# Finer square-sum pipeline, earlier tile turns, a split index load, and GpSimd helping with the last tile's regroup and sums

A Trainium2 kernel in raw Bass, reviewed for correctness before it was run.

## The reference

~~~python
import numpy as np
import jax
import jax.numpy as jnp
def _softmax(x, axis=-1):
    return jax.nn.softmax(x, axis=axis)
def _gelu(x):
    return jax.nn.gelu(x, approximate=True)
def _silu(x):
    return jax.nn.silu(x)
def _sigmoid(x):
    return jax.nn.sigmoid(x)
def _layernorm(x, axis=-1, eps=1e-05):
    m = jnp.mean(x, axis=axis, keepdims=True)
    v = jnp.var(x, axis=axis, keepdims=True)
    return (x - m) / jnp.sqrt(v + eps)
def _scatter_add(tgt, idx, src, axis=0):
    return tgt.at[idx].add(src)
def _segment_sum(src, seg, n):
    return jax.ops.segment_sum(src, seg, n)
kernel_name = 'mk_rec_standalone_d1_rec_r8_e2d238'
def setup_inputs(seed: int=0):
    np.random.seed(seed)
    _w = jnp.asarray
    def _rec_inputs():
        import jax
        import jax.numpy as jnp
        _rk = jax.random.key(seed)
        r_inputs = jnp.stack([jax.random.randint(jax.random.fold_in(jax.random.fold_in(_rk, 1), 0), (2048,), 0, 99999, jnp.int32), jax.random.randint(jax.random.fold_in(jax.random.fold_in(_rk, 1), 1), (2048,), 0, 12499, jnp.int32), jax.random.randint(jax.random.fold_in(jax.random.fold_in(_rk, 1), 2), (2048,), 4, 99997, jnp.int32), jax.random.randint(jax.random.fold_in(jax.random.fold_in(_rk, 1), 3), (2048,), 2, 99997, jnp.int32), jax.random.randint(jax.random.fold_in(jax.random.fold_in(_rk, 1), 4), (2048,), 1, 99988, jnp.int32), jax.random.randint(jax.random.fold_in(jax.random.fold_in(_rk, 1), 5), (2048,), 1, 99996, jnp.int32), jax.random.randint(jax.random.fold_in(jax.random.fold_in(_rk, 1), 6), (2048,), 12, 99997, jnp.int32), jax.random.randint(jax.random.fold_in(jax.random.fold_in(_rk, 1), 7), (2048,), 17, 99995, jnp.int32), jax.random.randint(jax.random.fold_in(jax.random.fold_in(_rk, 1), 8), (2048,), 0, 99998, jnp.int32), jax.random.randint(jax.random.fold_in(jax.random.fold_in(_rk, 1), 9), (2048,), 0, 99998, jnp.int32), jax.random.randint(jax.random.fold_in(jax.random.fold_in(_rk, 1), 10), (2048,), 3, 99993, jnp.int32), jax.random.randint(jax.random.fold_in(jax.random.fold_in(_rk, 1), 11), (2048,), 0, 99993, jnp.int32), jax.random.randint(jax.random.fold_in(jax.random.fold_in(_rk, 1), 12), (2048,), 1, 99988, jnp.int32), jax.random.randint(jax.random.fold_in(jax.random.fold_in(_rk, 1), 13), (2048,), 0, 99997, jnp.int32), jax.random.randint(jax.random.fold_in(jax.random.fold_in(_rk, 1), 14), (2048,), 3, 99993, jnp.int32), jax.random.randint(jax.random.fold_in(jax.random.fold_in(_rk, 1), 15), (2048,), 10, 99994, jnp.int32), jax.random.randint(jax.random.fold_in(jax.random.fold_in(_rk, 1), 16), (2048,), 10, 99998, jnp.int32), jax.random.randint(jax.random.fold_in(jax.random.fold_in(_rk, 1), 17), (2048,), 18, 99979, jnp.int32), jax.random.randint(jax.random.fold_in(jax.random.fold_in(_rk, 1), 18), (2048,), 1, 99996, jnp.int32), jax.random.randint(jax.random.fold_in(jax.random.fold_in(_rk, 1), 19), (2048,), 6, 99987, jnp.int32), jax.random.randint(jax.random.fold_in(jax.random.fold_in(_rk, 1), 20), (2048,), 6, 12500, jnp.int32), jax.random.randint(jax.random.fold_in(jax.random.fold_in(_rk, 1), 21), (2048,), 2, 12500, jnp.int32), jax.random.randint(jax.random.fold_in(jax.random.fold_in(_rk, 1), 22), (2048,), 7, 12498, jnp.int32), jax.random.randint(jax.random.fold_in(jax.random.fold_in(_rk, 1), 23), (2048,), 2, 99999, jnp.int32), jax.random.randint(jax.random.fold_in(jax.random.fold_in(_rk, 1), 24), (2048,), 29, 99990, jnp.int32), jax.random.randint(jax.random.fold_in(jax.random.fold_in(_rk, 1), 25), (2048,), 10, 99986, jnp.int32)], axis=1)
        return r_inputs
    r_inputs = _rec_inputs()
    def _L0_rec_setup():
        import jax, jax.numpy as jnp
        import numpy as np
        N_FEAT = 26
        VOCAB = 12500
        EMBED = 64
        OUT = 256
        BATCH = 2048
        key = jax.random.key(seed)
        ks = jax.random.split(key, 9)
        inputs = jax.random.randint(ks[0], (BATCH, N_FEAT), 0, VOCAB)
        tables = jax.random.normal(ks[1], (N_FEAT, VOCAB, EMBED), dtype=jnp.float32) * 0.05
        lin_w = jax.random.normal(ks[2], (N_FEAT * EMBED, OUT), dtype=jnp.float32) * 0.02
        lin_b = jnp.zeros((OUT,), dtype=jnp.float32)
        inner_w = jax.random.normal(ks[3], (OUT, N_FEAT), dtype=jnp.float32)
        w1 = jax.random.normal(ks[4], (OUT * 2, 32), dtype=jnp.float32) * 0.05
        b1 = jnp.zeros((32,), dtype=jnp.float32)
        w2 = jax.random.normal(ks[5], (32, 1), dtype=jnp.float32) * 0.1
        b2 = jnp.zeros((1,), dtype=jnp.float32)
        return {'inputs': inputs, 'tables': tables, 'lin_w': lin_w, 'lin_b': lin_b, 'inner_w': inner_w, 'w1': w1, 'b1': b1, 'w2': w2, 'b2': b2}
    _L0_rec_all = _L0_rec_setup()
    _L0_rec_in = {k: v for k, v in _L0_rec_all.items() if k in ('tables', 'lin_w', 'lin_b', 'inner_w', 'w1', 'b1', 'w2', 'b2')}
    del _L0_rec_all
    return {'r_inputs': r_inputs, 'L0_rec_tables': _L0_rec_in['tables'], 'L0_rec_lin_w': _L0_rec_in['lin_w'], 'L0_rec_lin_b': _L0_rec_in['lin_b'], 'L0_rec_inner_w': _L0_rec_in['inner_w'], 'L0_rec_w1': _L0_rec_in['w1'], 'L0_rec_b1': _L0_rec_in['b1'], 'L0_rec_w2': _L0_rec_in['w2'], 'L0_rec_b2': _L0_rec_in['b2']}
def reference(r_inputs, L0_rec_tables, L0_rec_lin_w, L0_rec_lin_b, L0_rec_inner_w, L0_rec_w1, L0_rec_b1, L0_rec_w2, L0_rec_b2):
    import jax
    import jax.numpy as jnp
    def _L0_rec_ref(inputs, tables, lin_w, lin_b, inner_w, w1, b1, w2, b2):
        import jax, jax.numpy as jnp
        import numpy as np
        N_FEAT = 26
        VOCAB = 12500
        EMBED = 64
        OUT = 256
        BATCH = 2048
        B = inputs.shape[0]
        emb = tables[jnp.arange(N_FEAT)[None, :], inputs]
        flat = emb.reshape(B, N_FEAT * EMBED)
        lz = flat @ lin_w + lin_b
        delta = jnp.einsum('bfe,of->boe', emb, inner_w)
        lp = jnp.sqrt(jnp.sum(delta * delta, axis=-1))
        prod_out = jnp.concatenate([lz, lp], axis=1)
        h = jax.nn.relu(prod_out @ w1 + b1)
        return jax.nn.sigmoid(h @ w2 + b2)
    y = _L0_rec_ref(r_inputs, L0_rec_tables, L0_rec_lin_w, L0_rec_lin_b, L0_rec_inner_w, L0_rec_w1, L0_rec_b1, L0_rec_w2, L0_rec_b2)
    return y
_drawn_inputs = setup_inputs
def setup_inputs(seed=0):
    import zlib
    import numpy as np
    out = dict(_drawn_inputs(seed))
    spreads = {'L0_rec_lin_b': (0.0, 2.0), 'L0_rec_b1': (0.0, 2.0)}
    factors = {'L0_rec_tables': 26.32, 'L0_rec_lin_w': 64.0, 'L0_rec_w1': 36.2, 'L0_rec_inner_w': 8.0}
    for name, (base, spread) in spreads.items():
        noise = np.random.default_rng([zlib.crc32(name.encode()), seed]).standard_normal(out[name].shape)
        drawn = base * np.exp(spread * noise) if base else spread * noise
        out[name] = jnp.asarray(drawn.astype(out[name].dtype))
    for name, factor in factors.items():
        out[name] = (out[name] * factor).astype(out[name].dtype)
    return out
~~~

## The kernel before

This version passed the check below.

~~~python
import concourse.bass as bass
from concourse import mybir
from contextlib import ExitStack
def product_network_kernel(
    nc: bass.Bass,
    r_inputs: bass.AP,
    tables: bass.AP,
    lin_w: bass.AP,
    lin_b: bass.AP,
    inner_w: bass.AP,
    w1: bass.AP,
    b1: bass.AP,
    w2: bass.AP,
    b2: bass.AP,
    out: bass.AP,
):
    fp32 = mybir.dt.float32
    fp32r = mybir.dt.float32r
    i32 = mybir.dt.int32
    u32 = mybir.dt.uint32
    ALU = mybir.AluOpType
    ACT = mybir.ActivationFunctionType
    AX_X = mybir.AxisListType.X
    B, F = r_inputs.shape
    _, V, E = tables.shape
    O = inner_w.shape[0]
    HID = w1.shape[1]
    P = 128
    TILES = B // P
    Q = 4
    EG = E // Q
    R = F * Q
    PARTS = 4
    K = PARTS * F
    OH = O // P
    BANK = 512
    GRP = BANK // P
    GRPS = EG // GRP
    STEP_COLS = 2 * BANK
    STEP_E = 2 * GRP
    CHUNKS = 4
    CH_STEPS = E // 2 // STEP_E
    STEPS = CHUNKS * CH_STEPS
    CH_COLS = CH_STEPS * STEP_COLS
    LAST = TILES // 2 - 1
    GATHER = 16 * F
    REGROUP = 16 * PARTS
    TURN_AT = 12
    ROOT_AT = 4
    LP_AT = 6
    Y_AT = 10
    table_rows = tables.rearrange("f v e -> (f v) e")
    idx_dram = r_inputs.rearrange("(p t) f -> p (t f)", p=P)
    out_dram = out.rearrange("(p t) o -> p (t o)", p=P)
    lin_dram = lin_w.rearrange("(r g) o -> r g o", g=EG)
    ctx = ExitStack()
    with ctx:
        def sb(name, shape, dt=fp32):
            return ctx.enter_context(nc.sbuf_tensor(name, shape, dt))
        def sem(name):
            return ctx.enter_context(nc.semaphore(name))
        idx_raw = sb("idx_raw", [P, TILES * F], i32)
        idx_lim = sb("idx_lim", [P, TILES * F])
        idx_neg = sb("idx_neg", [P, TILES * F])
        idx_row = sb("idx_row", [P, TILES, F], u32)
        feat_row = sb("feat_row", [P, TILES * F], i32)
        idx_stage = sb("idx_stage", [P, 2, F], u32)
        emb = [sb(f"emb{s}", [P, F, E]) for s in range(2)]
        emb_hi = [sb(f"emb_hi{s}", [R, EG, P], fp32r) for s in range(2)]
        emb_lo = [sb(f"emb_lo{s}", [R, EG, P], fp32r) for s in range(2)]
        emb_parts = [sb(f"emb_parts{s}", [K, E, P], fp32r) for s in range(2)]
        squares = sb("squares", [P, CHUNKS, CH_COLS])
        part_sum = sb("part_sum", [P, CHUNKS, P])
        sq_sum = sb("sq_sum", [P, OH, P])
        lp = sb("lp", [P, 2, OH, P])
        hid = sb("hid", [HID + 1, 2, P])
        y_all = sb("y_all", [P, TILES])
        y_sig = sb("y_sig", [P, TILES])
        ident = sb("ident", [P, P])
        inner_sb = sb("inner_sb", [P, OH, F])
        inner_parts = sb("inner_parts", [P, OH, PARTS, F])
        innerT = sb("innerT", [K, OH, P], fp32r)
        lin_sb = squares[0:R, 0, :].rearrange("r (g o) -> r g o", o=O)
        linT = sb("linT", [P, 2, 2, OH, R])
        fold_hi = sb("fold_hi", [R, EG, HID], fp32r)
        fold_lo = sb("fold_lo", [R, EG, HID], fp32r)
        w1_sb = sb("w1_sb", [P, 2 * OH, HID])
        lin_b_sb = sb("lin_b_sb", [P, OH])
        b1_sb = sb("b1_sb", [HID, 1])
        hid_bias = sb("hid_bias", [HID, 1])
        w2_sb = sb("w2_sb", [HID + 1, 1])
        delta = [ctx.enter_context(nc.psum_tensor(f"delta{i}", [P, STEP_COLS], fp32)) for i in range(2)]
        turned = [ctx.enter_context(nc.psum_tensor(f"turned{i}", [P, BANK], fp32)) for i in range(2)]
        head = [ctx.enter_context(nc.psum_tensor(f"head{i}", [P, BANK], fp32)) for i in range(2)]
        pre_h = [head[s][0:HID, 0:P] for s in range(2)]
        y_ps = [head[s][:, P:P + 1] for s in range(2)]
        bias_ps = head[0][0:HID, 0:1]
        idx_loaded = sem("idx_loaded")
        inner_loaded = sem("inner_loaded")
        lin_loaded = sem("lin_loaded")
        small_loaded = sem("small_loaded")
        feat_ready = sem("feat_ready")
        ident_ready = sem("ident_ready")
        ident_zero = sem("ident_zero")
        idx_limited = sem("idx_limited")
        idx_based = sem("idx_based")
        rows_ready = sem("rows_ready")
        inner_high = sem("inner_high")
        inner_split = sem("inner_split")
        inner_turned = sem("inner_turned")
        innerT_ready = sem("innerT_ready")
        lin_turned = sem("lin_turned")
        linT_ready = sem("linT_ready")
        fold_done = sem("fold_done")
        fold_high = sem("fold_high")
        fold_ready = sem("fold_ready")
        bias_done = sem("bias_done")
        bias_ready = sem("bias_ready")
        ones_ready = sem("ones_ready")
        staged = sem("staged")
        gather_begun = sem("gather_begun")
        gathered = [sem(f"gathered{s}") for s in range(2)]
        tile_turned = sem("tile_turned")
        high_ready = sem("high_ready")
        low_ready = sem("low_ready")
        regrouped = [[sem(f"regrouped{s}_{q}") for q in range(Q)] for s in range(2)]
        delta_done = sem("delta_done")
        squared = sem("squared")
        chunk_summed = sem("chunk_summed")
        half_summed = sem("half_summed")
        lp_ready = sem("lp_ready")
        linear_done = sem("linear_done")
        pre_h_done = sem("pre_h_done")
        hid_ready = sem("hid_ready")
        y_done = sem("y_done")
        y_kept = sem("y_kept")
        sig_ready = sem("sig_ready")
        out_stored = sem("out_stored")
        def count(j, s, each, more):
            return j * (2 * each) + (s * each + more)
        block = ctx.enter_context(nc.Block())
        @block.sync
        def _(sp):
            sp.dma_start(idx_raw[:, :], idx_dram).then_inc(idx_loaded, 16)
            sp.dma_start(inner_sb[:, :, :], inner_w.rearrange("(p h) f -> p h f", h=OH)).then_inc(inner_loaded, 16)
            sp.dma_start(w1_sb[:, :, :].rearrange("p (c h) n -> p c h n", h=OH),
                         w1.rearrange("(c p h) n -> p c h n", p=P, h=OH)).then_inc(small_loaded, 16)
            sp.dma_start(lin_b_sb[:, :], lin_b.rearrange("(p h) -> p h", h=OH)).then_inc(small_loaded, 16)
            sp.dma_start(b1_sb[:, :], b1.rearrange("(p o) -> p o", o=1)).then_inc(small_loaded, 16)
            sp.dma_start(w2_sb[0:HID, :], w2).then_inc(small_loaded, 16)
            sp.dma_start(w2_sb[HID:HID + 1, :], b2.rearrange("(p o) -> p o", o=1)).then_inc(small_loaded, 16)
            sp.dma_start(lin_sb[:, :, :], lin_dram).then_inc(lin_loaded, 16)
            def regroup_tile(j, s, first_use):
                sp.wait_ge(low_ready, count(j, s, GRPS, GRPS))
                if not first_use:
                    sp.wait_ge(delta_done, count(j, s, STEPS, -STEPS))
                for q in range(Q):
                    for part in range(PARTS):
                        src = (emb_hi, emb_lo)[part % 2][s]
                        sp.dma_start(emb_parts[s][part * F:(part + 1) * F, q * EG:(q + 1) * EG, :].bitcast(fp32),
                                     src[q::Q, :, :].bitcast(fp32)).then_inc(regrouped[s][q], 16)
            regroup_tile(0, 0, True)
            regroup_tile(0, 1, True)
            with sp.Fori(1, TILES // 2) as j:
                regroup_tile(j, 0, False)
                regroup_tile(j, 1, False)
            sp.wait_ge(sig_ready, 1)
            sp.dma_start(out_dram, y_sig[:, :]).then_inc(out_stored, 16)
            sp.wait_ge(out_stored, 16)
        @block.gpsimd
        def _(pool):
            nc.gpsimd.iota(feat_row[:, :].rearrange("p (t f) -> p t f", f=F), [[0, TILES], [V, F]],
                           base=0, channel_multiplier=0).then_inc(feat_ready, 1)
            nc.gpsimd.memset(ident[:, :], 0.0).then_inc(ident_zero, 1)
            pool.wait_ge(ident_zero, 1)
            nc.gpsimd.affine_select(out=ident[:, :], in_=ident[:, :], compare_op=ALU.not_equal, fill=1.0,
                                    base=0, pattern=[[-1, P]], channel_multiplier=1).then_inc(ident_ready, 1)
            def gather_tile(j, s, first_use):
                pool.wait_ge(staged, count(j, s, 1, 1))
                if not first_use:
                    pool.wait_ge(tile_turned, count(j, s, GRPS, -GRPS))
                pool.sem_inc(gather_begun, 1)
                for f in range(F):
                    nc.gpsimd.indirect_dma_start(
                        emb[s][:, f, :], None, table_rows,
                        bass.IndirectOffsetOnAxis(ap=idx_stage[:, s, f:f + 1], axis=0)).then_inc(gathered[s], 16)
            gather_tile(0, 0, True)
            gather_tile(0, 1, True)
            with pool.Fori(1, TILES // 2) as j:
                gather_tile(j, 0, False)
                gather_tile(j, 1, False)
        @block.tensor
        def _(pe):
            pe.wait_ge(ident_ready, 1)
            pe.wait_ge(inner_split, 1)
            for h in range(OH):
                last = nc.tensor.transpose(turned[0][0:K, h * P:(h + 1) * P],
                                           inner_parts[:, h, :, :].rearrange("p c f -> p (c f)"), ident[:, :])
            last.then_inc(inner_turned, 1)
            pe.wait_ge(small_loaded, 16 * 5)
            for h in range(OH):
                last = nc.tensor.matmul(bias_ps, w1_sb[:, h, :], lin_b_sb[:, h:h + 1],
                                        start=(h == 0), stop=(h == OH - 1))
            last.then_inc(bias_done, 1)
            pe.wait_ge(lin_loaded, 16)
            def fold_products(i):
                pe.wait_ge(linT_ready, i + 1)
                for g in range(2):
                    for h in range(OH):
                        nc_last = nc.tensor.matmul(head[1][0:R, (2 * i + g) * HID:(2 * i + g + 1) * HID],
                                                   linT[:, i % 2, g, h, :], w1_sb[:, h, :],
                                                   start=(h == 0), stop=(h == OH - 1))
                nc_last.then_inc(fold_done, 1)
            for i in range(EG // 2):
                if i >= 2:
                    pe.wait_ge(linT_ready, i - 1)
                for g in range(2):
                    for h in range(OH):
                        c = (g * OH + h) * P
                        last = nc.tensor.transpose(delta[i % 2][:, c:c + R],
                                                   lin_sb[:, 2 * i + g, h::OH], ident[0:R, 0:R])
                last.then_inc(lin_turned, 1)
                if i >= 1:
                    fold_products(i - 1)
            fold_products(EG // 2 - 1)
            pe.wait_ge(fold_ready, 1)
            pe.wait_ge(bias_ready, 1)
            pe.wait_ge(innerT_ready, 1)
            def turn_tile(j, s):
                pe.wait_ge(gathered[s], (j + 1) * GATHER)
                for k in range(GRPS):
                    if k >= 2:
                        pe.wait_ge(low_ready, count(j, s, GRPS, k - 1))
                    for g in range(GRP):
                        last = nc.tensor.transpose(
                            turned[k % 2][0:R, g * P:(g + 1) * P],
                            emb[s][:, :, :].rearrange("p f e -> p (f e)")[:, k * GRP + g::EG], ident[:, :])
                    last.then_inc(tile_turned, 1)
            def delta_step(j, s, step, first_tile):
                chunk, e0 = step // CH_STEPS, step % CH_STEPS * STEP_E
                m, h = chunk // OH, chunk % OH
                q, first_e = divmod(m * E // 2 + e0, EG)
                if h == 0 and first_e == 0:
                    pe.wait_ge(regrouped[s][q], (j + 1) * REGROUP)
                if step >= 2 or not first_tile:
                    pe.wait_ge(squared, count(j, s, STEPS, step - 1))
                for i in range(2):
                    e = m * E // 2 + e0 + i * GRP
                    last = nc.tensor.matmul(delta[step % 2][:, i * BANK:(i + 1) * BANK], innerT[:, h, :],
                                            emb_parts[s][:, e:e + GRP, :].rearrange("k e b -> k (e b)"),
                                            start=True, stop=True)
                last.then_inc(delta_done, 1)
            def linear_part(s, g):
                for part, (w, x) in enumerate(((fold_lo, emb_lo), (fold_lo, emb_hi), (fold_hi, emb_lo),
                                               (fold_hi, emb_hi))):
                    last = nc.tensor.matmul(pre_h[s], w[:, g, :], x[s][:, g, :],
                                            start=(g == 0 and part == 0), stop=False)
                return last
            def finish_lp(j, s):
                pe.wait_ge(lp_ready, count(j, s, 1, 1))
                for h in range(OH):
                    last = nc.tensor.matmul(pre_h[s], w1_sb[:, OH + h, :], lp[:, s, h, :],
                                            start=False, stop=(h == OH - 1))
                last.then_inc(pre_h_done, 1)
            def finish_y(j, s):
                pe.wait_ge(hid_ready, count(j, s, 1, 1))
                nc.tensor.matmul(y_ps[s], hid[:, s, :], w2_sb[:, :], start=True, stop=True).then_inc(y_done, 1)
            def tile(j, s, before, after, first_use=False):
                for step in range(STEPS):
                    if before is not None and step == LP_AT:
                        finish_lp(*before)
                    if before is not None and step == Y_AT:
                        finish_y(*before)
                    if after is not None and step == TURN_AT:
                        turn_tile(*after)
                    delta_step(j, s, step, before is None)
                    if step == 0 and not first_use:
                        pe.wait_ge(y_kept, count(j, s, 1, -1))
                    last = linear_part(s, step)
                last.then_inc(linear_done, 1)
            turn_tile(0, 0)
            tile(0, 0, None, (0, 1), first_use=True)
            tile(0, 1, (0, 0), (1, 0), first_use=True)
            with pe.Fori(1, LAST) as j:
                tile(j, 0, (j - 1, 1), (j, 1))
                tile(j, 1, (j, 0), (j + 1, 0))
            tile(LAST, 0, (LAST - 1, 1), (LAST, 1))
            tile(LAST, 1, (LAST, 0), None)
            finish_lp(LAST, 1)
            finish_y(LAST, 1)
        @block.scalar
        def _(act):
            act.wait_ge(inner_turned, 1)
            nc.scalar.copy(innerT[:, :, :].rearrange("k h o -> k (h o)"),
                           turned[0][0:K, 0:OH * P]).then_inc(innerT_ready, 1)
            for i in range(EG // 2):
                act.wait_ge(lin_turned, i + 1)
                if i >= 2:
                    act.wait_ge(fold_done, i - 1)
                nc.scalar.copy(linT[:, i % 2, :, :, :].rearrange("p g h c -> p (g h) c"),
                               delta[i % 2][:, 0:2 * OH * P].rearrange("p (n c) -> p n c", c=P)[:, :, 0:R]).then_inc(linT_ready, 1)
            def keep_turned(j, s, first_use):
                if not first_use:
                    act.wait_ge(linear_done, count(j, s, 1, -1))
                for k in range(GRPS):
                    act.wait_ge(tile_turned, count(j, s, GRPS, k + 1))
                    nc.scalar.copy(emb_hi[s][:, k * GRP:(k + 1) * GRP, :].rearrange("r g b -> r (g b)"),
                                   turned[k % 2][0:R, :]).then_inc(high_ready, 1)
            def square_step(j, s, step, first_tile):
                chunk = step // CH_STEPS
                act.wait_ge(delta_done, count(j, s, STEPS, step + 1))
                if not first_tile and step % CH_STEPS == 0:
                    act.wait_ge(chunk_summed, count(j, s, CHUNKS, chunk + 1 - CHUNKS))
                c = step % CH_STEPS * STEP_COLS
                nc.scalar.activation(squares[:, chunk, c:c + STEP_COLS], delta[step % 2][:, :],
                                     ACT.Square).then_inc(squared, 1)
            def root(j, s, first_use):
                act.wait_ge(half_summed, count(j, s, OH, OH))
                if not first_use:
                    act.wait_ge(pre_h_done, count(j, s, 1, -1))
                nc.scalar.activation(lp[:, s, :, :].rearrange("p h b -> p (h b)"),
                                     sq_sum[:, :, :].rearrange("p h b -> p (h b)"), ACT.Sqrt).then_inc(lp_ready, 1)
            def tile(j, s, before, after):
                for step in range(STEPS):
                    if before is not None and step == ROOT_AT:
                        root(*before)
                    if after is not None and step == TURN_AT:
                        keep_turned(*after)
                    square_step(j, s, step, before is None)
            keep_turned(0, 0, True)
            tile(0, 0, None, (0, 1, True))
            tile(0, 1, (0, 0, True), (1, 0, False))
            tile(1, 0, (0, 1, True), (1, 1, False))
            tile(1, 1, (1, 0, False), (2, 0, False))
            with act.Fori(2, LAST) as j:
                tile(j, 0, (j - 1, 1, False), (j, 1, False))
                tile(j, 1, (j, 0, False), (j + 1, 0, False))
            tile(LAST, 0, (LAST - 1, 1, False), (LAST, 1, False))
            tile(LAST, 1, (LAST, 0, False), None)
            root(LAST, 1, False)
            act.wait_ge(y_kept, TILES)
            nc.scalar.activation(y_sig[:, :], y_all[:, :], ACT.Sigmoid).then_inc(sig_ready, 1)
        @block.vector
        def _(dve):
            dve.wait_ge(idx_loaded, 16)
            nc.vector.tensor_scalar(idx_lim[:, :], idx_raw[:, :], -V, V - 1, ALU.max, ALU.min).then_inc(idx_limited, 1)
            dve.wait_ge(idx_limited, 1)
            nc.vector.tensor_scalar(idx_neg[:, :], idx_lim[:, :], 0, V, ALU.is_lt, ALU.mult).then_inc(idx_based, 1)
            dve.wait_ge(idx_based, 1)
            nc.vector.tensor_tensor(idx_lim[:, :], idx_lim[:, :], idx_neg[:, :], ALU.add).then_inc(idx_based, 1)
            dve.wait_ge(idx_based, 2)
            dve.wait_ge(feat_ready, 1)
            nc.vector.tensor_tensor(idx_row[:, :, :].rearrange("p t f -> p (t f)"), idx_lim[:, :],
                                    feat_row[:, :], ALU.add).then_inc(rows_ready, 1)
            dve.wait_ge(rows_ready, 1)
            for s in range(2):
                nc.vector.tensor_copy(idx_stage[:, s, :], idx_row[:, s, :]).then_inc(staged, 1)
            nc.vector.memset(hid[HID:HID + 1, :, :], 1.0).then_inc(ones_ready, 1)
            dve.wait_ge(inner_loaded, 16)
            for part in range(2):
                last = nc.vector.tensor_copy(inner_parts[:, :, part, :].bitcast(fp32r), inner_sb[:, :, :])
            last.then_inc(inner_high, 1)
            dve.wait_ge(inner_high, 1)
            for part in range(2, PARTS):
                last = nc.vector.tensor_tensor(inner_parts[:, :, part, :], inner_sb[:, :, :], inner_parts[:, :, 0, :],
                                               ALU.subtract)
            last.then_inc(inner_split, 1)
            dve.wait_ge(bias_done, 1)
            nc.vector.tensor_tensor(hid_bias[:, :], bias_ps, b1_sb[:, :], ALU.add).then_inc(bias_ready, 1)
            dve.wait_ge(fold_done, EG // 2)
            nc.vector.tensor_copy(fold_hi[:, :, :].rearrange("r g n -> r (g n)"),
                                  head[1][0:R, 0:EG * HID]).then_inc(fold_high, 1)
            dve.wait_ge(fold_high, 1)
            nc.vector.tensor_tensor(fold_lo[:, :, :].rearrange("r g n -> r (g n)"), head[1][0:R, 0:EG * HID],
                                    fold_hi[:, :, :].bitcast(fp32).rearrange("r g n -> r (g n)"),
                                    ALU.subtract).then_inc(fold_ready, 1)
            dve.wait_ge(bias_ready, 1)
            def sum_chunk(j, s, chunk, first_tile):
                dve.wait_ge(squared, count(j, s, STEPS, CH_STEPS * (chunk + 1)))
                nc.vector.tensor_reduce(part_sum[:, chunk, :], squares[:, chunk, :].rearrange("p (e b) -> p b e", b=P),
                                        AX_X, ALU.add).then_inc(chunk_summed, 1)
                if chunk >= OH:
                    h = chunk - OH
                    dve.wait_ge(chunk_summed, count(j, s, CHUNKS, chunk + 1))
                    if not first_tile:
                        dve.wait_ge(lp_ready, count(j, s, 1, 0))
                    nc.vector.tensor_tensor(sq_sum[:, h, :], part_sum[:, h, :], part_sum[:, chunk, :],
                                            ALU.add).then_inc(half_summed, 1)
            def relu(j, s):
                dve.wait_ge(pre_h_done, count(j, s, 1, 1))
                nc.vector.tensor_scalar(hid[0:HID, s, :], pre_h[s], hid_bias[:, :], 0.0,
                                        ALU.add, ALU.max).then_inc(hid_ready, 1)
            def keep_y(j, s):
                dve.wait_ge(y_done, count(j, s, 1, 1))
                nc.vector.tensor_copy(y_all[:, bass.ds(count(j, s, 1, 0), 1)], y_ps[s]).then_inc(y_kept, 1)
            def split_turned(j, s, stage_next):
                for k in range(GRPS):
                    dve.wait_ge(high_ready, count(j, s, GRPS, k + 1))
                    cols = slice(k * GRP, (k + 1) * GRP)
                    nc.vector.tensor_tensor(emb_lo[s][:, cols, :].rearrange("r g b -> r (g b)"),
                                            turned[k % 2][0:R, :],
                                            emb_hi[s][:, cols, :].bitcast(fp32).rearrange("r g b -> r (g b)"),
                                            ALU.subtract).then_inc(low_ready, 1)
                if stage_next:
                    dve.wait_ge(gathered[s], (j + 1) * GATHER)
                    nc.vector.tensor_copy(idx_stage[:, s, :],
                                          idx_row[:, bass.ds(count(j, s, 1, 2), 1), :].rearrange("p t f -> p (t f)")
                                          ).then_inc(staged, 1)
            def tile(j, s, before, after):
                for chunk in range(CHUNKS):
                    if after is not None and chunk * CH_STEPS == TURN_AT:
                        split_turned(*after)
                    if before is not None and chunk == 1:
                        relu(*before)
                    if before is not None and chunk == 3:
                        keep_y(*before)
                    sum_chunk(j, s, chunk, before is None)
            split_turned(0, 0, True)
            tile(0, 0, None, (0, 1, True))
            tile(0, 1, (0, 0), (1, 0, True))
            with dve.Fori(1, LAST - 1) as j:
                tile(j, 0, (j - 1, 1), (j, 1, True))
                tile(j, 1, (j, 0), (j + 1, 0, True))
            tile(LAST - 1, 0, (LAST - 2, 1), (LAST - 1, 1, True))
            tile(LAST - 1, 1, (LAST - 1, 0), (LAST, 0, False))
            tile(LAST, 0, (LAST - 1, 1), (LAST, 1, False))
            tile(LAST, 1, (LAST, 0), None)
            relu(LAST, 1)
            keep_y(LAST, 1)
_INS = ['r_inputs', 'L0_rec_tables', 'L0_rec_lin_w', 'L0_rec_lin_b', 'L0_rec_inner_w',
        'L0_rec_w1', 'L0_rec_b1', 'L0_rec_w2', 'L0_rec_b2']
_OUTS = [((2048, 1), 'float32')]
def kernel(**inputs):
    import numpy as _np
    import concourse.bacc as _bacc
    from concourse import mybir as _mybir
    from concourse.bass_utils import run_bass_kernel_spmd as _run
    nc = _bacc.Bacc("TRN2", target_bir_lowering=False, num_devices=1)
    arrays, args = {}, []
    for name in _INS:
        a = _np.ascontiguousarray(inputs[name])
        arrays[f"in_{name}_dram"] = a
        args.append(nc.dram_tensor(f"in_{name}_dram", a.shape, _mybir.dt.from_np(a.dtype), kind="ExternalInput").ap())
    for i, (shape, dtype) in enumerate(_OUTS):
        dt = _mybir.dt.from_np(_np.dtype(dtype))
        args.append(nc.dram_tensor(f"out_{i}_dram", shape, dt, kind="ExternalOutput").ap())
    product_network_kernel(nc, *args)
    r = _run(nc, [arrays], core_ids=[0])
    return r.results[0]["out_0_dram"]
~~~

## The change

The change shortens the kernel's head and tail and smooths its steady state. Squares are summed in eight two-step pieces per tile instead of four chunks, and the turn and split of the next tile move to an earlier point. Indices of the first two tiles are loaded and turned into row numbers on their own, so the first gathers start sooner. In the last tile GpSimd, which has no more gathers, takes six of the sixteen regroup DMAs and two of the eight sums, and ScalarE applies the final sigmoid straight from PSUM.

~~~diff
--- before.py
+++ after.py
@@ -37,16 +37,19 @@
     GRP = BANK // P
     GRPS = EG // GRP
     STEP_COLS = 2 * BANK
     STEP_E = 2 * GRP
-    CHUNKS = 4
-    CH_STEPS = E // 2 // STEP_E
-    STEPS = CHUNKS * CH_STEPS
-    CH_COLS = CH_STEPS * STEP_COLS
+    RUN = E // 2 // STEP_E
+    STEPS = 2 * OH * RUN
+    SUM_STEPS = 2
+    SUMS = STEPS // SUM_STEPS
+    PARTIAL = SUMS // OH
     LAST = TILES // 2 - 1
     GATHER = 16 * F
     REGROUP = 16 * PARTS
-    TURN_AT = 12
+    TURN_AT, LOW_AT = 8, 2
+    LAST_TURN_AT, LAST_LOW_AT = 12, 4
+    RELU_AT, KEEP_Y_AT = 2, 6
     ROOT_AT = 4
     LP_AT = 6
     Y_AT = 10
     table_rows = tables.rearrange("f v e -> (f v) e")
@@ -61,27 +64,28 @@
             return ctx.enter_context(nc.semaphore(name))
         idx_raw = sb("idx_raw", [P, TILES * F], i32)
         idx_lim = sb("idx_lim", [P, TILES * F])
         idx_neg = sb("idx_neg", [P, TILES * F])
+        idx_pos = sb("idx_pos", [P, TILES * F])
         idx_row = sb("idx_row", [P, TILES, F], u32)
         feat_row = sb("feat_row", [P, TILES * F], i32)
         idx_stage = sb("idx_stage", [P, 2, F], u32)
         emb = [sb(f"emb{s}", [P, F, E]) for s in range(2)]
         emb_hi = [sb(f"emb_hi{s}", [R, EG, P], fp32r) for s in range(2)]
         emb_lo = [sb(f"emb_lo{s}", [R, EG, P], fp32r) for s in range(2)]
         emb_parts = [sb(f"emb_parts{s}", [K, E, P], fp32r) for s in range(2)]
-        squares = sb("squares", [P, CHUNKS, CH_COLS])
-        part_sum = sb("part_sum", [P, CHUNKS, P])
+        squares = sb("squares", [P, STEPS, STEP_COLS])
+        part_sum = sb("part_sum", [P, OH, PARTIAL, P])
         sq_sum = sb("sq_sum", [P, OH, P])
         lp = sb("lp", [P, 2, OH, P])
         hid = sb("hid", [HID + 1, 2, P])
-        y_all = sb("y_all", [P, TILES])
+        y_all = sb("y_all", [P, TILES - 1])
         y_sig = sb("y_sig", [P, TILES])
         ident = sb("ident", [P, P])
         inner_sb = sb("inner_sb", [P, OH, F])
         inner_parts = sb("inner_parts", [P, OH, PARTS, F])
         innerT = sb("innerT", [K, OH, P], fp32r)
-        lin_sb = squares[0:R, 0, :].rearrange("r (g o) -> r g o", o=O)
+        lin_sb = squares[0:R, 0:EG * O // STEP_COLS, :].rearrange("r s (g o) -> r (s g) o", o=O)
         linT = sb("linT", [P, 2, 2, OH, R])
         fold_hi = sb("fold_hi", [R, EG, HID], fp32r)
         fold_lo = sb("fold_lo", [R, EG, HID], fp32r)
         w1_sb = sb("w1_sb", [P, 2 * OH, HID])
@@ -94,17 +98,18 @@
         head = [ctx.enter_context(nc.psum_tensor(f"head{i}", [P, BANK], fp32)) for i in range(2)]
         pre_h = [head[s][0:HID, 0:P] for s in range(2)]
         y_ps = [head[s][:, P:P + 1] for s in range(2)]
         bias_ps = head[0][0:HID, 0:1]
-        idx_loaded = sem("idx_loaded")
+        idx_loaded = [sem(f"idx_loaded{i}") for i in range(2)]
         inner_loaded = sem("inner_loaded")
         lin_loaded = sem("lin_loaded")
         small_loaded = sem("small_loaded")
         feat_ready = sem("feat_ready")
         ident_ready = sem("ident_ready")
         ident_zero = sem("ident_zero")
         idx_limited = sem("idx_limited")
         idx_based = sem("idx_based")
+        idx_positive = sem("idx_positive")
         rows_ready = sem("rows_ready")
         inner_high = sem("inner_high")
         inner_split = sem("inner_split")
         inner_turned = sem("inner_turned")
@@ -122,12 +127,15 @@
         gathered = [sem(f"gathered{s}") for s in range(2)]
         tile_turned = sem("tile_turned")
         high_ready = sem("high_ready")
         low_ready = sem("low_ready")
+        regrouped_too = [sem(f"regrouped_too_{q}") for q in range(Q)]
         regrouped = [[sem(f"regrouped{s}_{q}") for q in range(Q)] for s in range(2)]
         delta_done = sem("delta_done")
         squared = sem("squared")
-        chunk_summed = sem("chunk_summed")
+        part_summed = sem("part_summed")
+        folded = sem("folded")
+        pool_summed = sem("pool_summed")
         half_summed = sem("half_summed")
         lp_ready = sem("lp_ready")
         linear_done = sem("linear_done")
         pre_h_done = sem("pre_h_done")
@@ -137,35 +145,46 @@
         sig_ready = sem("sig_ready")
         out_stored = sem("out_stored")
         def count(j, s, each, more):
             return j * (2 * each) + (s * each + more)
+        def regroup(eng, s, q, part):
+            src = (emb_hi, emb_lo)[part % 2][s]
+            return eng.dma_start(emb_parts[s][part * F:(part + 1) * F, q * EG:(q + 1) * EG, :].bitcast(fp32),
+                                 src[q::Q, :, :].bitcast(fp32))
+        SP_PARTS = [(0, 1, 2), (0, 1), (0, 1, 2), (0, 1)]
+        POOL_PARTS = [tuple(p for p in range(PARTS) if p not in parts) for parts in SP_PARTS]
+        POOL_SUMS = (1, 3)
+        def place(n):
+            run = n * SUM_STEPS // RUN
+            return run % OH, run // OH * (PARTIAL // 2) + n % (PARTIAL // 2)
         block = ctx.enter_context(nc.Block())
         @block.sync
         def _(sp):
-            sp.dma_start(idx_raw[:, :], idx_dram).then_inc(idx_loaded, 16)
+            sp.dma_start(idx_raw[:, 0:2 * F], idx_dram[:, 0:2 * F]).then_inc(idx_loaded[0], 16)
+            sp.dma_start(idx_raw[:, 2 * F:], idx_dram[:, 2 * F:]).then_inc(idx_loaded[1], 16)
             sp.dma_start(inner_sb[:, :, :], inner_w.rearrange("(p h) f -> p h f", h=OH)).then_inc(inner_loaded, 16)
             sp.dma_start(w1_sb[:, :, :].rearrange("p (c h) n -> p c h n", h=OH),
                          w1.rearrange("(c p h) n -> p c h n", p=P, h=OH)).then_inc(small_loaded, 16)
             sp.dma_start(lin_b_sb[:, :], lin_b.rearrange("(p h) -> p h", h=OH)).then_inc(small_loaded, 16)
             sp.dma_start(b1_sb[:, :], b1.rearrange("(p o) -> p o", o=1)).then_inc(small_loaded, 16)
             sp.dma_start(w2_sb[0:HID, :], w2).then_inc(small_loaded, 16)
             sp.dma_start(w2_sb[HID:HID + 1, :], b2.rearrange("(p o) -> p o", o=1)).then_inc(small_loaded, 16)
             sp.dma_start(lin_sb[:, :, :], lin_dram).then_inc(lin_loaded, 16)
-            def regroup_tile(j, s, first_use):
+            def regroup_tile(j, s, first_use, parts=(range(PARTS),) * Q):
                 sp.wait_ge(low_ready, count(j, s, GRPS, GRPS))
                 if not first_use:
                     sp.wait_ge(delta_done, count(j, s, STEPS, -STEPS))
                 for q in range(Q):
-                    for part in range(PARTS):
-                        src = (emb_hi, emb_lo)[part % 2][s]
-                        sp.dma_start(emb_parts[s][part * F:(part + 1) * F, q * EG:(q + 1) * EG, :].bitcast(fp32),
-                                     src[q::Q, :, :].bitcast(fp32)).then_inc(regrouped[s][q], 16)
+                    for part in parts[q]:
+                        regroup(sp, s, q, part).then_inc(regrouped[s][q], 16)
             regroup_tile(0, 0, True)
             regroup_tile(0, 1, True)
-            with sp.Fori(1, TILES // 2) as j:
+            with sp.Fori(1, LAST) as j:
                 regroup_tile(j, 0, False)
                 regroup_tile(j, 1, False)
-            sp.wait_ge(sig_ready, 1)
+            regroup_tile(LAST, 0, False)
+            regroup_tile(LAST, 1, False, SP_PARTS)
+            sp.wait_ge(sig_ready, 2)
             sp.dma_start(out_dram, y_sig[:, :]).then_inc(out_stored, 16)
             sp.wait_ge(out_stored, 16)
         @block.gpsimd
         def _(pool):
@@ -188,8 +207,26 @@
             gather_tile(0, 1, True)
             with pool.Fori(1, TILES // 2) as j:
                 gather_tile(j, 0, False)
                 gather_tile(j, 1, False)
+            pool.wait_ge(low_ready, TILES * GRPS)
+            for q in range(Q):
+                for part in POOL_PARTS[q]:
+                    regroup(nc.gpsimd, 1, q, part).then_inc(regrouped_too[q], 16)
+            folds = 0
+            for n in POOL_SUMS:
+                h, k = place(n)
+                pool.wait_ge(squared, (TILES - 1) * STEPS + SUM_STEPS * (n + 1))
+                sq = squares[:, n * SUM_STEPS:(n + 1) * SUM_STEPS, :].rearrange("p s c -> p (s c)")
+                cols = SUM_STEPS * STEP_COLS // 2
+                while cols > P:
+                    nc.gpsimd.tensor_tensor(sq[:, 0:cols], sq[:, 0:cols], sq[:, cols:2 * cols],
+                                            ALU.add).then_inc(folded, 1)
+                    folds += 1
+                    pool.wait_ge(folded, folds)
+                    cols //= 2
+                nc.gpsimd.tensor_tensor(part_sum[:, h, k, :], sq[:, 0:P], sq[:, P:2 * P],
+                                        ALU.add).then_inc(pool_summed, 1)
         @block.tensor
         def _(pe):
             pe.wait_ge(ident_ready, 1)
             pe.wait_ge(inner_split, 1)
@@ -235,14 +272,18 @@
                         last = nc.tensor.transpose(
                             turned[k % 2][0:R, g * P:(g + 1) * P],
                             emb[s][:, :, :].rearrange("p f e -> p (f e)")[:, k * GRP + g::EG], ident[:, :])
                     last.then_inc(tile_turned, 1)
-            def delta_step(j, s, step, first_tile):
-                chunk, e0 = step // CH_STEPS, step % CH_STEPS * STEP_E
-                m, h = chunk // OH, chunk % OH
+            def delta_step(j, s, step, first_tile, last_tile):
+                run, e0 = step // RUN, step % RUN * STEP_E
+                m, h = run // OH, run % OH
                 q, first_e = divmod(m * E // 2 + e0, EG)
                 if h == 0 and first_e == 0:
-                    pe.wait_ge(regrouped[s][q], (j + 1) * REGROUP)
+                    if last_tile:
+                        pe.wait_ge(regrouped_too[q], 16 * len(POOL_PARTS[q]))
+                        pe.wait_ge(regrouped[s][q], j * REGROUP + 16 * len(SP_PARTS[q]))
+                    else:
+                        pe.wait_ge(regrouped[s][q], (j + 1) * REGROUP)
                 if step >= 2 or not first_tile:
                     pe.wait_ge(squared, count(j, s, STEPS, step - 1))
                 for i in range(2):
                     e = m * E // 2 + e0 + i * GRP
@@ -264,17 +305,17 @@
                 last.then_inc(pre_h_done, 1)
             def finish_y(j, s):
                 pe.wait_ge(hid_ready, count(j, s, 1, 1))
                 nc.tensor.matmul(y_ps[s], hid[:, s, :], w2_sb[:, :], start=True, stop=True).then_inc(y_done, 1)
-            def tile(j, s, before, after, first_use=False):
+            def tile(j, s, before, after, first_use=False, turn_at=TURN_AT):
                 for step in range(STEPS):
                     if before is not None and step == LP_AT:
                         finish_lp(*before)
                     if before is not None and step == Y_AT:
                         finish_y(*before)
-                    if after is not None and step == TURN_AT:
+                    if after is not None and step == turn_at:
                         turn_tile(*after)
-                    delta_step(j, s, step, before is None)
+                    delta_step(j, s, step, before is None, after is None)
                     if step == 0 and not first_use:
                         pe.wait_ge(y_kept, count(j, s, 1, -1))
                     last = linear_part(s, step)
                 last.then_inc(linear_done, 1)
@@ -283,9 +324,9 @@
             tile(0, 1, (0, 0), (1, 0), first_use=True)
             with pe.Fori(1, LAST) as j:
                 tile(j, 0, (j - 1, 1), (j, 1))
                 tile(j, 1, (j, 0), (j + 1, 0))
-            tile(LAST, 0, (LAST - 1, 1), (LAST, 1))
+            tile(LAST, 0, (LAST - 1, 1), (LAST, 1), turn_at=LAST_TURN_AT)
             tile(LAST, 1, (LAST, 0), None)
             finish_lp(LAST, 1)
             finish_y(LAST, 1)
         @block.scalar
@@ -306,26 +347,23 @@
                     act.wait_ge(tile_turned, count(j, s, GRPS, k + 1))
                     nc.scalar.copy(emb_hi[s][:, k * GRP:(k + 1) * GRP, :].rearrange("r g b -> r (g b)"),
                                    turned[k % 2][0:R, :]).then_inc(high_ready, 1)
             def square_step(j, s, step, first_tile):
-                chunk = step // CH_STEPS
                 act.wait_ge(delta_done, count(j, s, STEPS, step + 1))
-                if not first_tile and step % CH_STEPS == 0:
-                    act.wait_ge(chunk_summed, count(j, s, CHUNKS, chunk + 1 - CHUNKS))
-                c = step % CH_STEPS * STEP_COLS
-                nc.scalar.activation(squares[:, chunk, c:c + STEP_COLS], delta[step % 2][:, :],
-                                     ACT.Square).then_inc(squared, 1)
+                if not first_tile and step % SUM_STEPS == 0:
+                    act.wait_ge(part_summed, count(j, s, SUMS, step // SUM_STEPS + 1 - SUMS))
+                nc.scalar.activation(squares[:, step, :], delta[step % 2][:, :], ACT.Square).then_inc(squared, 1)
             def root(j, s, first_use):
                 act.wait_ge(half_summed, count(j, s, OH, OH))
                 if not first_use:
                     act.wait_ge(pre_h_done, count(j, s, 1, -1))
                 nc.scalar.activation(lp[:, s, :, :].rearrange("p h b -> p (h b)"),
                                      sq_sum[:, :, :].rearrange("p h b -> p (h b)"), ACT.Sqrt).then_inc(lp_ready, 1)
-            def tile(j, s, before, after):
+            def tile(j, s, before, after, turn_at=TURN_AT):
                 for step in range(STEPS):
                     if before is not None and step == ROOT_AT:
                         root(*before)
-                    if after is not None and step == TURN_AT:
+                    if after is not None and step == turn_at:
                         keep_turned(*after)
                     square_step(j, s, step, before is None)
             keep_turned(0, 0, True)
             tile(0, 0, None, (0, 1, True))
@@ -334,28 +372,34 @@
             tile(1, 1, (1, 0, False), (2, 0, False))
             with act.Fori(2, LAST) as j:
                 tile(j, 0, (j - 1, 1, False), (j, 1, False))
                 tile(j, 1, (j, 0, False), (j + 1, 0, False))
-            tile(LAST, 0, (LAST - 1, 1, False), (LAST, 1, False))
+            tile(LAST, 0, (LAST - 1, 1, False), (LAST, 1, False), turn_at=LAST_TURN_AT)
             tile(LAST, 1, (LAST, 0, False), None)
             root(LAST, 1, False)
-            act.wait_ge(y_kept, TILES)
-            nc.scalar.activation(y_sig[:, :], y_all[:, :], ACT.Sigmoid).then_inc(sig_ready, 1)
+            act.wait_ge(y_kept, TILES - 1)
+            nc.scalar.activation(y_sig[:, 0:TILES - 1], y_all[:, :], ACT.Sigmoid).then_inc(sig_ready, 1)
+            act.wait_ge(y_done, TILES)
+            nc.scalar.activation(y_sig[:, TILES - 1:TILES], y_ps[1], ACT.Sigmoid).then_inc(sig_ready, 1)
         @block.vector
         def _(dve):
-            dve.wait_ge(idx_loaded, 16)
-            nc.vector.tensor_scalar(idx_lim[:, :], idx_raw[:, :], -V, V - 1, ALU.max, ALU.min).then_inc(idx_limited, 1)
-            dve.wait_ge(idx_limited, 1)
-            nc.vector.tensor_scalar(idx_neg[:, :], idx_lim[:, :], 0, V, ALU.is_lt, ALU.mult).then_inc(idx_based, 1)
-            dve.wait_ge(idx_based, 1)
-            nc.vector.tensor_tensor(idx_lim[:, :], idx_lim[:, :], idx_neg[:, :], ALU.add).then_inc(idx_based, 1)
-            dve.wait_ge(idx_based, 2)
-            dve.wait_ge(feat_ready, 1)
-            nc.vector.tensor_tensor(idx_row[:, :, :].rearrange("p t f -> p (t f)"), idx_lim[:, :],
-                                    feat_row[:, :], ALU.add).then_inc(rows_ready, 1)
+            for i, (cols, rows, done) in enumerate((
+                    (slice(0, 2 * F), idx_stage[:, :, :].rearrange("p t f -> p (t f)"), staged),
+                    (slice(2 * F, TILES * F), idx_row[:, 2:, :].rearrange("p t f -> p (t f)"), rows_ready))):
+                dve.wait_ge(idx_loaded[i], 16)
+                nc.vector.tensor_scalar(idx_lim[:, cols], idx_raw[:, cols], -V, V - 1,
+                                        ALU.max, ALU.min).then_inc(idx_limited, 1)
+                dve.wait_ge(idx_limited, i + 1)
+                nc.vector.tensor_scalar(idx_neg[:, cols], idx_lim[:, cols], 0, V,
+                                        ALU.is_lt, ALU.mult).then_inc(idx_based, 1)
+                dve.wait_ge(idx_based, i + 1)
+                nc.vector.tensor_tensor(idx_pos[:, cols], idx_lim[:, cols], idx_neg[:, cols],
+                                        ALU.add).then_inc(idx_positive, 1)
+                dve.wait_ge(idx_positive, i + 1)
+                dve.wait_ge(feat_ready, 1)
+                nc.vector.tensor_tensor(rows, idx_pos[:, cols], feat_row[:, cols],
+                                        ALU.add).then_inc(done, 2 if i == 0 else 1)
             dve.wait_ge(rows_ready, 1)
-            for s in range(2):
-                nc.vector.tensor_copy(idx_stage[:, s, :], idx_row[:, s, :]).then_inc(staged, 1)
             nc.vector.memset(hid[HID:HID + 1, :, :], 1.0).then_inc(ones_ready, 1)
             dve.wait_ge(inner_loaded, 16)
             for part in range(2):
                 last = nc.vector.tensor_copy(inner_parts[:, :, part, :].bitcast(fp32r), inner_sb[:, :, :])
@@ -374,19 +418,27 @@
             nc.vector.tensor_tensor(fold_lo[:, :, :].rearrange("r g n -> r (g n)"), head[1][0:R, 0:EG * HID],
                                     fold_hi[:, :, :].bitcast(fp32).rearrange("r g n -> r (g n)"),
                                     ALU.subtract).then_inc(fold_ready, 1)
             dve.wait_ge(bias_ready, 1)
-            def sum_chunk(j, s, chunk, first_tile):
-                dve.wait_ge(squared, count(j, s, STEPS, CH_STEPS * (chunk + 1)))
-                nc.vector.tensor_reduce(part_sum[:, chunk, :], squares[:, chunk, :].rearrange("p (e b) -> p b e", b=P),
-                                        AX_X, ALU.add).then_inc(chunk_summed, 1)
-                if chunk >= OH:
-                    h = chunk - OH
-                    dve.wait_ge(chunk_summed, count(j, s, CHUNKS, chunk + 1))
+            def sum_squares(j, s, n, first_tile, last_tile):
+                h, k = place(n)
+                if not (last_tile and n in POOL_SUMS):
+                    dve.wait_ge(squared, count(j, s, STEPS, SUM_STEPS * (n + 1)))
+                    nc.vector.tensor_reduce(part_sum[:, h, k, :],
+                                            squares[:, n * SUM_STEPS:(n + 1) * SUM_STEPS, :].rearrange(
+                                                "p s (e b) -> p b (s e)", b=P),
+                                            AX_X, ALU.add).then_inc(part_summed, 1)
+                if k == PARTIAL - 1:
+                    if last_tile:
+                        own = [i for i in range(n + 1) if i not in POOL_SUMS]
+                        dve.wait_ge(part_summed, (TILES - 1) * SUMS + len(own))
+                        dve.wait_ge(pool_summed, max(i for i, m in enumerate(POOL_SUMS, 1) if place(m)[0] == h))
+                    else:
+                        dve.wait_ge(part_summed, count(j, s, SUMS, n + 1))
                     if not first_tile:
                         dve.wait_ge(lp_ready, count(j, s, 1, 0))
-                    nc.vector.tensor_tensor(sq_sum[:, h, :], part_sum[:, h, :], part_sum[:, chunk, :],
-                                            ALU.add).then_inc(half_summed, 1)
+                    nc.vector.tensor_reduce(sq_sum[:, h, :], part_sum[:, h, :, :].rearrange("p k b -> p b k"),
+                                            AX_X, ALU.add).then_inc(half_summed, 1)
             def relu(j, s):
                 dve.wait_ge(pre_h_done, count(j, s, 1, 1))
                 nc.vector.tensor_scalar(hid[0:HID, s, :], pre_h[s], hid_bias[:, :], 0.0,
                                         ALU.add, ALU.max).then_inc(hid_ready, 1)
@@ -405,29 +457,28 @@
                     dve.wait_ge(gathered[s], (j + 1) * GATHER)
                     nc.vector.tensor_copy(idx_stage[:, s, :],
                                           idx_row[:, bass.ds(count(j, s, 1, 2), 1), :].rearrange("p t f -> p (t f)")
                                           ).then_inc(staged, 1)
-            def tile(j, s, before, after):
-                for chunk in range(CHUNKS):
-                    if after is not None and chunk * CH_STEPS == TURN_AT:
+            def tile(j, s, before, after, low_at=LOW_AT):
+                for n in range(SUMS):
+                    if before is not None and n == RELU_AT:
+                        relu(*before)
+                    if after is not None and n == low_at:
                         split_turned(*after)
-                    if before is not None and chunk == 1:
-                        relu(*before)
-                    if before is not None and chunk == 3:
+                    if before is not None and n == KEEP_Y_AT:
                         keep_y(*before)
-                    sum_chunk(j, s, chunk, before is None)
+                    sum_squares(j, s, n, before is None, after is None)
             split_turned(0, 0, True)
             tile(0, 0, None, (0, 1, True))
             tile(0, 1, (0, 0), (1, 0, True))
             with dve.Fori(1, LAST - 1) as j:
                 tile(j, 0, (j - 1, 1), (j, 1, True))
                 tile(j, 1, (j, 0), (j + 1, 0, True))
             tile(LAST - 1, 0, (LAST - 2, 1), (LAST - 1, 1, True))
             tile(LAST - 1, 1, (LAST - 1, 0), (LAST, 0, False))
-            tile(LAST, 0, (LAST - 1, 1), (LAST, 1, False))
+            tile(LAST, 0, (LAST - 1, 1), (LAST, 1, False), low_at=LAST_LOW_AT)
             tile(LAST, 1, (LAST, 0), None)
             relu(LAST, 1)
-            keep_y(LAST, 1)
 _INS = ['r_inputs', 'L0_rec_tables', 'L0_rec_lin_w', 'L0_rec_lin_b', 'L0_rec_inner_w',
         'L0_rec_w1', 'L0_rec_b1', 'L0_rec_w2', 'L0_rec_b2']
 _OUTS = [((2048, 1), 'float32')]
 def kernel(**inputs):
~~~

## The check

The check is the build for the chip, then a run in the instruction-level simulator with its race detector on. The run must end, and the outputs must be finite and agree with the reference within bounds. The ways it can end:

A. it passes
B. a data race: two accesses to the same memory (SBUF, PSUM or DRAM) that nothing orders, a PSUM bank conflict among them
C. a semaphore race: a wait that different increments can meet, or an increment or clear that is not ordered with a wait and can change what the wait sees
D. deadlock or hang: instructions wait on each other for ever, whether the build finds the cycle, the simulator stops, or the run times out
E. NaN or inf turns up in an output or on the way
F. wrong values: finite, but they differ from the reference by more than the check allows
G. a read of memory that was never written or still holds another tile's data, or an access out of bounds
H. the build refuses the kernel: no space, an operand or instruction that the hardware rules do not allow, or a check of the builder such as low-precision accumulation
I. the chip stops the program with an error

## The review, before the run

Sizes: STEPS=16, RUN=4, SUMS=8, PARTIAL=4, TILES=16, LAST=7. Tiles are numbered t = 2j+s.

**GpSimd writes to `part_sum` (riskiest).** `place` gives n=1 → (h0,k1) and n=3 → (h1,k1). In tile 14 DVE reads h0 at n=5 and h1 at n=7.
- For n=1 Pool waits `squared` ≥ 240+4 = 244, which precedes `root` of tile 14 on ScalarE, so `half_summed` does not order it. Another chain does. Step 3 of tile 15 on PE follows `pe.wait_ge(y_kept, count(j, s, 1, -1))` = 14. That increment is `keep_y` of tile 13, issued by DVE in tile 14 at KEEP_Y_AT=6, after the n=5 reduction. It is ordered, with one piece to spare.
- For n=3 Pool waits `squared` ≥ 248. Steps 4–7 follow `root` of tile 14, which waited `half_summed` ≥ 30. Ordered.

**GpSimd folds.** The widths are 1024, 512, 256, each followed by `pool.wait_ge(folded, folds)`, then 128+128 into `part_sum`. Column period 128 matches b. Nothing rewrites `squares` afterwards, and DVE skips those pieces.

**DVE counts in the last tile.** At n=5 `own` is [0,2,4,5], so the wait is 124. At n=7 it is 126. The `pool_summed` waits are 1 and 2. All match the increments.

**DVE reuse of `part_sum`.** In an ordinary tile the n=7 wait on `part_summed` covers the h0 read. `relu` at n=2 waits `pre_h_done`, which follows `half_summed`, before h1 is rewritten.

**Regroup split.** SP sends 3,2,3,2 parts and Pool 1,2,1,2 into disjoint partitions.
- PE waits `regrouped[1][q]` ≥ 448+48 or 448+32, and `regrouped_too[q]` ≥ 16 or 32. Separate semaphores keep the two queues apart.
- Pool omits the `delta_done` wait. `low_ready` ≥ 64 implies `tile_turned` 64, issued by PE in tile 14, after every tile 13 read of `emb_parts[1]`.

**`squares` reuse.** ScalarE waits `part_summed` at each even step for the matching piece of the tile before. For tile 15 that is 113+n, which tile 14 supplies. `lin_sb` still covers 4×1024 columns, and `(s g)` merges by stride.

**Deadlock.**
- In tile t DVE does n=0,1, then `relu`, then `split_turned`. `relu` needs PE step 6, which needs the root at ScalarE step 4 and sums already finished in t−1.
- The split needs the copies at ScalarE step 8, which need squares 0–7 and no further DVE sums of tile t.
- PE step 10 needs `hid_ready`, given before the split. `keep_y` at n=6 needs only step 10.
- In tile 14 PE and ScalarE both turn at 12 and DVE splits at n=4. This closes as well.

**Index path.** Each half has its own load semaphore, disjoint columns, and a wait before every dependent read. `idx_row[:, 0:2]` is never written, but staging reads indices 2 to 15 only. Row numbers stay below 325000, exact in fp32.

**`staged`.** One instruction adds 2, and gathers wait 1, 2, then 3 onward. Both slots are written by that instruction, so the counts hold. The Trainium skill's overview lists compute semaphores as incrementing by 1; an assembler refusing 2 on a compute instruction is the main build risk.

**Tail.** `y_all` has 15 columns, filled by tiles 0–14, and `y_kept` reaches 15. The last sigmoid waits `y_done` ≥ 16 and reads `y_ps[1]`, the right slot, after `relu` has left that bank. SP waits `sig_ready` ≥ 2.

**Space.** SBUF comes to about 206,200 bytes per partition, under the roughly 208 KiB (212,992 bytes) that the Trainium skill's SBUF page gives as usable. PSUM is unchanged at eight banks. GpSimd touches SBUF only.

**Numerics.** Only the order of fp32 additions changes.

Least trust: the `part_sum` handover to GpSimd for n=1, which hangs on the `y_kept` chain, and then the increment of 2.

A 82%, B 5%, C 3%, D 2%, E 0.5%, F 1%, G 1%, H 5%, I 0.5%.

Forecast: A.

## The result

The version passed the check.

## Why

The run passed, so the build accepted the kernel, the race detector reported nothing and the values agreed. The orders below are read from the code. None of the altered versions was run.

**GpSimd writing `part_sum`.** `place` maps n=0,1,4,5 to h=0 and n=2,3,6,7 to h=1, so DVE reduces h=0 at n=5 and h=1 at n=7. Call the tile with j=7, s=0 tile 14 and the one with s=1 tile 15.
- For n=3 GpSimd waits for `squared` ≥ 240+8 = 248. ScalarE reaches that only after `root` of tile 14 at step 4, which waited for `half_summed` ≥ 30. Tile 14's reductions are therefore finished.
- For n=1 it waits for 244, which ScalarE reaches before that `root`. What orders it is `pe.wait_ge(y_kept, count(j, s, 1, -1))` at PE's step 0 of tile 15, which asks for 14. The fourteenth `y_kept` comes from `keep_y` in DVE's tile 14 at `KEEP_Y_AT` = 6, directly after the n=5 reduction in DVE's program order.
- With `KEEP_Y_AT` = 5 the copy would come before that reduction, and no other wait found in the code would hold GpSimd back from `part_sum[:, 0, 1, :]` (not run).

**Turn and split points.** While the split is pending, PE's turn stops at k=2 on `low_ready`, and ScalarE stops in `keep_turned`. DVE must reach the split using only squares made before the turn.
- With `TURN_AT, LOW_AT = 8, 2` DVE needs squares 0–3 of that tile, and with 12 and 4 it needs squares 0–7.
- With `LOW_AT` = 5 and the turn still at 8, DVE would first wait for squares 8 and 9. PE's step 8 would stand behind its turn, and the three engines would hang (not run).

**The divided regroup.** `SP_PARTS` leaves GpSimd 1, 2, 1 and 2 parts. PE waits for `regrouped_too[q]` ≥ 16 or 32, and for `regrouped[1][q]` ≥ 448+48 or 448+32. Each wait is that semaphore's final total, so no partial completion can meet it. GpSimd has no `delta_done` wait. Its `low_ready` ≥ 64 follows PE's turn at step 12 of tile 14, and step 11 had waited for `squared` ≥ 234. Every matmul of tile 13 on `emb_parts[1]` had ended by then.

**Counts in the last tile.** DVE makes six sums there. Its waits are 120+4 = 124 at n=5 and 120+6 = 126 at n=7. The ordinary target of 128 at n=7 would never arrive, because GpSimd's two sums raise `pool_summed` instead.

**Folds.** Adds of width 1024, 512 and 256 are each followed by `pool.wait_ge(folded, folds)`, and a last 128+128 add goes to `part_sum`. Every width is a multiple of P = 128, so each batch column keeps its place.

**Index staging.** One instruction writes both slots and raises `staged` by 2, meeting the first gathers' waits of 1 and 2. Later gathers wait for 3 and up. `idx_row[:, 0:2]` stays unwritten, and the staging copies read only indices 2 to 15.

The evidence is one pass before the change and one after. It does not show which chain the detector used for `part_sum`, nor whether any speed was gained.

## On a chip

The pass does not show that a chip adds 2 to `staged` from one VectorE instruction, since the Trainium skill's overview says compute semaphores increment by 1. The n=1 handover also relies on a later DVE instruction's `y_kept` increment standing for an earlier reduction's finished reads. That rests on the code's order on one engine, and no chip run is shown.

## The review in hindsight

The forecast was right. The step that decided it was the search for what holds back GpSimd's n=1 write. The review saw that `root` of tile 14 comes too late for it and found the `y_kept` wait at PE's step 0 instead. Its counts of 124, 126, 448+48 and 448+32 are correct.

One remark does not say whose slack it means: "It is ordered, with one piece to spare." `keep_y` runs at the start of n=6, right after the n=5 reduction. Moving it one piece earlier puts it in front of that reduction, so DVE has no piece to spare. The slack is on the other side: PE waits at step 0, while GpSimd waits for the squares of step 3.

The increment of 2 was named as the main build risk. The pass closes that for the build and the simulator.

The deadlock paragraph reaches the right end but gives no bound. Comparing twice the split's piece number with the turn's step number would have given one: 4 against 8, and 8 against 12.

## What to carry to other kernels

When work on a shared buffer moves to another engine, look for the wait that holds the new writer behind the old reader, and check each piece separately: here two pieces of one buffer are covered by two different chains. When some of a semaphore's increments move to another semaphore, recount every later target on both. When a stage moves earlier in a pipeline, check that no engine must first finish work which another engine issues only after that stage.
